# A change to a kernel

A Trainium2 kernel in raw Bass. Each change is traced through the code before it is run; then its result is given, and at the end why.

## The inputs

The reference program's inputs, by name, type and shape:

~~~text
L0_attn_x: float32 [8, 512, 128]
L0_attn_w_qkv: float32 [128, 3072]
L0_attn_w_out: float32 [1024, 128]
L0_attn_b_out: float32 [128]
L0_ffn_norm_gamma: float32 [128]
L0_ffn_slot_norm_gamma: float32 [128]
L0_ffn_slot_embeds: float32 [8, 64, 128]
L0_ffn_w1: float32 [8, 128, 512]
L0_ffn_b1: float32 [8, 512]
L0_ffn_w2: float32 [8, 512, 128]
L0_ffn_b2: float32 [8, 128]
L1_attn_w_kv_down: float32 [128, 128]
L1_attn_w_kv_up: float32 [128, 2048]
L1_attn_w_q: float32 [128, 1024]
L1_attn_w_out: float32 [1024, 128]
L1_ffn_gate_w: float32 [128, 8]
L1_ffn_w1: float32 [8, 128, 512]
L1_ffn_b1: float32 [8, 512]
L1_ffn_w2: float32 [8, 512, 128]
L1_ffn_b2: float32 [8, 128]
~~~

## The kernel

This version passes the check below. Parts that the changes do not touch are left out, as marked.

~~~python
from contextlib import ExitStack
import numpy as np
import concourse.bass as bass
from concourse import mybir
P = 128
B, T, D = 8, 512, 128
TT = T // P
NT = B * TT
H, DH = 16, 64
E_SLOT, S_SLOT = 8, 64
SLOTS = E_SLOT * S_SLOT
E_MOE, TOPK = 8, 2
HID = 512
HB = HID // P
# ... lines 15 to 20 left out
U32 = mybir.dt.uint32
AX = mybir.AxisListType.X
PAIRS = H // 2
N_PAIRS = B * PAIRS
HALF = B // 2
# ... lines 26 to 33 left out
class Core:
    def __init__(self, nc, ctx):
        self.nc, self.ctx, self.in_use = nc, ctx, []
        self.x = self.sb("x_tokens", [P, NT, D])
        self.ident = self.sb("ident", [P, P])
        self.tile_stats = self.sb("tile_stats", [P, NT, 6])
        self.early = self.sb("early", [P, 2, 2, HID])
# ... lines 41 to 48 left out
        self.biases = self.sb("biases", [P, E_MOE, HB + 1])
        self.sums = self.sb("sums", [P, B])
        self.st = stats_buffers(self, None, "st")
# ... lines 52 to 54 left out
        self.index = self.sb("index", [HALF, 2, 8], U32)
        self.bank = [ctx.enter_context(nc.psum_tensor(f"bank{i}", [P, 512], F32)) for i in range(8)]
    def sb(self, name, shape, dt=F32, ctx=None):
        return (ctx or self.ctx).enter_context(self.nc.sbuf_tensor(name, shape, dt))
    def sem(self, name):
        self.in_use.append(self.nc.alloc_semaphore(name=name))
        return self.in_use[-1]
# ... lines 62 to 65 left out
def start_at_one(engine, *semaphores):
    for s in semaphores:
        engine.sem_inc(s, 1)
class Links:
    def __init__(self, engine, semaphore):
        self.engine, self.semaphore, self.count = engine, semaphore, 0
    def __call__(self, ins):
        self.count += 1
# ... lines 74 to 81 stand in the diff
    link(nc.vector.tensor_tensor(a, even, odd, ALU.subtract))
    link(nc.vector.tensor_tensor(a, a, a, ALU.mult))
    link(nc.vector.tensor_tensor(var, bn[:, :, 2], bn[:, :, 5], ALU.add))
    link(nc.vector.tensor_scalar(var, var, 1.0 / D, None, ALU.mult))
    link(nc.vector.scalar_tensor_tensor(out=var, in0=a, scalar=0.25, in1=var, op0=ALU.mult, op1=ALU.add))
    if rms:
# ... lines 88 to 98 stand in the diff
def gate_logits(core, pe, g, to, s_lg):
    pe.matmul(to[0:HALF, 0:E_MOE], core.sums[:, HALF * g:HALF * (g + 1)], core.gate[:], start=True,
# ... lines 101 to 110 left out
def choose(core, dve, link, g, s_exp, s_ix):
# ... lines 112 to 116 left out
    nc.vector.max_index(core.index[:, g], best, prob).then_inc(s_ix, 1)
    dve.wait_ge(s_ix, 1)
ALL = slice(0, NT)
# ... lines 120 to 125 stand in the diff
            return core.sb(f"{pre}_{name}", shape, dt, ctx)
        self.pre, self.w, self.alibi, self.qk = pre, w, alibi, qk
        self.w_split = sb("w_split", [P, 3, 2, H * DH], F32R)
# ... lines 129 to 134 stand in the diff
def past(value):
    return not isinstance(value, int) or value > 0
def attend(core, att, xt_hi, xt_lo, rest):
    nc, x, ident, bank = core.nc, core.x, core.ident, core.bank
    pre, alibi, w_split = att.pre, att.alibi, att.w_split
    xs, ys, zs = bank[0:2], bank[2:4], bank[4:6]
# ... lines 141 to 145 left out
    with ExitStack() as ctx:
        def sb(name, shape, dt=F32):
            return core.sb(f"{pre}_{name}", shape, dt, ctx)
        def sem(name):
            return core.sem(f"{pre}a_{name}")
# ... lines 151 to 165 left out
        s_v, s_vc = sem("v_ready"), sem("v_copied")
        s_s, s_sh, s_e = sem("scores"), sem("shifted"), sem("exps")
# ... lines 168 to 170 left out
        s_stat, s_go = sem("stats"), sem("scores_seen")
        s_rel, s_wo = sem("rel_in"), sem("wo_in")
        if alibi:
# ... lines 174 to 189 stand in the diff
        def leads_at(b, k, slot):
            return alibi and b == B - 1 and k == slot
# ... lines 192 to 209 left out
        with nc.Block() as block:
            @block.sync
            def _(sp):
# ... lines 213 to 217 left out
                if rest[0] == 0:
                    sp.wait_ge(s_xl, 1)
                for j in range(TT):
                    tokens(0, j)
                if alibi:
                    sp.dma_start(bout[:], att.w["b_out"].rearrange("(o d) -> o d", o=1)
                                 .broadcast_to([P, D])).then_inc(s_bout, 16)
                sp.dma_start(wo[:], att.w["out"].rearrange("(n p) c -> p n c", p=P)).then_inc(s_wo, 16)
                with sp.Fori(1, B) as b:
# ... lines 227 to 232 stand in the diff
                    pool.wait_ge(s_bout, 16)
                    for j, b in enumerate(rest):
                        pool.wait_ge(s_xn, j + 1)
                        tiles = x[:, TT * b:TT * (b + 1)]
                        nc.gpsimd.tensor_tensor(tiles, tiles, bout[:, None, :].broadcast_to([P, TT, D]),
# ... lines 238 to 251 stand in the diff
                    if 2 <= j < 4:
                        pe.wait_ge(s_xl, j - 1)
# ... lines 254 to 257 left out
                    ins.then_inc(s_turned, 1)
                def project(b, k, i):
                    n, p = PAIRS * b + k, k % PAIRS
                    to, done = (xs[0], s_q) if i == 0 else (xs[1], s_k)
# ... lines 262 to 339 left out
                def sum_values(b, k):
                    n, p, ring = PAIRS * b + k, k % PAIRS, k % 2
                    pe.wait_ge(s_td, 2 * n + 2)
                    pe.wait_ge(s_ta, 3 * n + 3)
                    pe.wait_ge(s_vc, 8 * b + k // 4 * 4 + 4)
                    if not isinstance(n, int) or n + 2 < N_PAIRS:
                        pe.wait_ge(s_sh, 8 * (n + 2) + 7)
                    else:
                        pe.wait_ge(s_ac, n)
                    for j in range(TT):
                        for u in range(2):
                            at = PT_AT[u, j]
                            col = P * (p % 4) + DH * u
                            ins = pe.matmul(zs[0][DH * u:DH * u + DH, P * j:T], v[:, p // 4, j, col:col + DH],
                                            pt[:, ring, at:at + T - P * j], start=j == 0, stop=j == TT - 1)
                    ins.then_inc(s_a, 1)
# ... lines 356 to 366 left out
                def slot(b, k, work):
                    if "S" in work:
                        scores(b, k)
                    if "T" in work:
                        turn(b, k - 1, 0)
                        turn(b, k - 1, 1)
                    if "P" in work:
                        project(b, k + 1, 0)
                    if "T" in work:
                        turn(b, k - 1, 2)
                    if "P" in work:
                        project(b, k + 1, 1)
                    if "T" in work:
                        turn(b, k - 1, 3)
                    if "V" in work:
# ... lines 382 to 400 stand in the diff
                        for j in range(1 if rest[0] == 0 else 0, 2):
# ... lines 402 to 404 left out
                if rest[0] == 0:
                    turn_rest(0)
                    pe.wait_ge(s_xl, 1)
                slots(slot)
            @block.scalar
            def _(act):
# ... lines 411 to 420 left out
                def q_high(b, k):
                    act.wait_ge(s_q, PAIRS * b + k + 1)
                    nc.scalar.copy(q_pair[:, k % 2, 0], xs[0][:]).then_inc(s_qh, 1)
                def k_high(b, k):
                    act.wait_ge(s_k, PAIRS * b + k + 1)
                    nc.scalar.copy(k_pair[:, k % 2, 0], xs[1][:]).then_inc(s_kh, 1)
                def v_copy(b, k):
                    act.wait_ge(s_v, PAIRS * b + k + 3)
                    nc.scalar.copy(v[:, (k + 2) // 4 % 2, (k + 2) % 4], zs[1][:]).then_inc(s_vc, 1)
                def av_copy(b, k):
                    act.wait_ge(s_a, PAIRS * b + k + 1)
                    nc.scalar.copy(av_t[:], zs[0][:]).then_inc(s_ac, 1)
# ... lines 433 to 445 stand in the diff
                    rest_high(0)
# ... lines 447 to 452 stand in the diff
                        turn_copy(b, k - 1, 0)
                    if "S" in work:
                        exponential(b, k, 1)
                        exponential(b, k, 2)
                    if "T" in work:
                        turn_copy(b, k - 1, 1)
                    if "S" in work:
                        exponential(b, k, 3)
                    if "P" in work:
                        q_high(b, k + 1)
# ... lines 463 to 470 left out
                    if "T" in work:
# ... lines 472 to 487 stand in the diff
                            rest_high(j)
# ... lines 489 to 492 left out
            def _(dve):
# ... lines 494 to 533 left out
                def tile_stats(b, tiles):
                    dve.wait_ge(s_x, PAIRS * (b + 1))
                    for t in tiles:
                        tile = TT * b + t
                        nc.vector.bn_stats(core.tile_stats[:, tile], x[:, tile]).then_inc(s_stat, 1)
                def normed(j):
                    if j >= 2:
                        dve.wait_ge(s_turned, j - 1)
                    for t in range(TT):
                        tile = TT * rest[j] + t
# ... lines 544 to 563 stand in the diff
                                            xt_hi[:, rest[j]].bitcast(F32), ALU.subtract).then_inc(s_xl, 1)
# ... lines 565 to 575 left out
                def slot(b, k, work):
                    if leads_at(b, k, PAIRS):
                        dve.wait_ge(s_stat, TT * (B - 1))
                        norm_chain(core, dve, link, core.st, ready, s_var, s_root, 2, rms=True,
                                   meanwhile=lambda: turns_and_output(b, k))
# ... lines 581 to 586 left out
                    if "T" in work:
# ... lines 588 to 593 stand in the diff
                        turn_copy(b, k - 1, 4)
# ... lines 595 to 600 left out
                    if "S" in work:
# ... lines 602 to 619 stand in the diff
                        for j in range(1 if rest[0] == 0 else 0, 2):
# ... lines 621 to 623 left out
                    if alibi and isinstance(b, int) and b == 0 and k == 2:
                        dve.wait_ge(s_bias, HALF)
                slots(slot)
def refine_root(nc, link, y, v, a):
    link(nc.vector.tensor_tensor(a, y, y, ALU.mult))
    link(nc.vector.tensor_tensor(a, a, v, ALU.mult))
    link(nc.vector.tensor_scalar(a, a, -0.5, 1.5, ALU.mult, ALU.add))
    link(nc.vector.tensor_tensor(y, y, a, ALU.mult))
def slots_of_pair(pair):
    return pair[:].rearrange("p b t -> p (b t)").rearrange("p (e b s) -> p e b s", e=E_SLOT, b=B)
def soft_moe(core, pre, w, spare, att=None, att_in=()):
    nc, x = core.nc, core.x
    with ExitStack() as ctx:
        def sb(name, shape, dt=F32):
            return core.sb(f"{pre}_{name}", shape, dt, ctx)
# ... lines 639 to 657 left out
    nc, x, ident, bank = core.nc, core.x, core.ident, core.bank
# ... lines 659 to 661 left out
        def sb(name, shape, dt=F32):
            return core.sb(f"{pre}_{name}", shape, dt, ctx)
        def sem(name):
            return core.sem(f"{pre}d_{name}")
        st = core.st
# ... lines 667 to 678 left out
        s_stat, s_chain, s_var, s_root = sem("stats"), sem("chain"), sem("var"), sem("root")
# ... lines 680 to 729 left out
                        ins = nc.vector.tensor_scalar(z[:, s, t], x[:, k], st["mean"][:, k, None], st["rstd"][:, k, None],
                                                      ALU.subtract, ALU.mult)
# ... lines 732 to 831 left out
                def turn_tokens(b, s):
                    pe.wait_ge(s_z, b + 1)
                    if not isinstance(b, int) or b > 0:
                        pe.wait_ge(s_zl, b)
                    if not isinstance(b, int) or b > 2:
                        pe.wait_ge(s_slc, 1 + b - 3)
                    for t in range(TT):
                        ins = pe.transpose(turned[:, P * t:P * t + P], z[:, s, t], ident[:])
                    ins.then_inc(s_zm, 1)
# ... lines 841 to 911 left out
    nc, bank = core.nc, core.bank
# ... lines 913 to 915 left out
        def sb(name, shape, dt=F32):
            return core.sb(f"{pre}_{name}", shape, dt, ctx)
        def sem(name):
            return core.sem(f"{pre}e_{name}")
        w1, w2 = core.early[:, :, 0], core.early[:, :, 1]
# ... lines 921 to 926 left out
        s_w = [sem("expert0_in"), sem("expert1_in")]
# ... lines 928 to 974 left out
                def second_layer(e, u):
                    pe.wait_ge(s_w2l, e + 1)
                    if not isinstance(e, int) or e > 1:
                        pe.wait_ge(s_oc, e - 1)
                    for c in range(HB):
                        cols = slice(P * c, P * c + P)
                        pe.wait_ge(s_hh, HB * e + c + 1)
                        pe.matmul(out_t[u][:], w2_hi[:, u, cols], hid_hi[:, u, c], start=c == 0, stop=False)
                        pe.matmul(out_t[u][:], w2_lo[:, u, cols], hid_hi[:, u, c], start=False, stop=False)
                        pe.wait_ge(s_hl, HB * e + c + 1)
                        ins = pe.matmul(out_t[u][:], w2_hi[:, u, cols], hid_lo[:, u, c], start=False,
                                        stop=c == HB - 1)
                    ins.then_inc(s_o, 1)
# ... lines 988 to 1035 left out
    nc, x, ident, bank = core.nc, core.x, core.ident, core.bank
    turned, out, xt_bank = bank[0:3], bank[3:6], bank[6:8]
    xt_hi, xt_lo, w_split = core.pair_hi, core.pair_lo, att.w_split
    ST = SLOTS // P
    with ExitStack() as ctx:
        def sb(name, shape, dt=F32):
            return core.sb(f"{pre}_{name}", shape, dt, ctx)
        def sem(name):
            return core.sem(f"{pre}c_{name}")
        out_rows = sb("out_rows", [P, 3, ST, D])
        wq, wk = (core.early[:, i].rearrange("p a c -> p (a c)") for i in range(2))
        wv = sb("wv", [P, H * DH])
        q_scale = sb("q_scale", [P, H])
        bout = sb("bout", [P, D])
        st = stats_buffers(core, ctx, pre + "_first")
        xn = sb("xn", [P, HALF, TT, D])
        first_tiles = slice(0, TT * HALF)
# ... lines 1053 to 1056 left out
        s_stat, s_chain, s_var, s_root = sem("stats"), sem("chain"), sem("var"), sem("root")
        s_xn, s_turned, s_xh, s_xl = sem("xn_ready"), sem("x_turned"), sem("xt_hi"), sem("xt_lo")
        s_bias = sem("bias_added")
# ... lines 1060 to 1094 left out
                def turn_tokens(b):
                    pe.wait_ge(s_xn, b + 1)
                    if b >= 2:
                        pe.wait_ge(s_xl, b - 1)
                    for t in range(TT):
                        ins = pe.transpose(xt_bank[b % 2][:, P * t:P * t + P], xn[:, b, t], ident[:])
                    ins.then_inc(s_turned, 1)
# ... lines 1102 to 1131 left out
                def xt_high(b):
                    act.wait_ge(s_turned, b + 1)
                    nc.scalar.copy(xt_hi[:, b], xt_bank[b % 2][:]).then_inc(s_xh, 1)
# ... lines 1135 to 1161 left out
                        ins = nc.vector.tensor_scalar(xn[:, b, k % TT], x[:, k], st["mean"][:, k:k + 1],
                                                      st["rstd"][:, k:k + 1], ALU.subtract, ALU.mult)
                    ins.then_inc(s_xn, 1)
                def xt_low(b):
                    dve.wait_ge(s_xh, b + 1)
                    nc.vector.tensor_tensor(xt_lo[:, b], xt_bank[b % 2][:], xt_hi[:, b].bitcast(F32),
                                            ALU.subtract).then_inc(s_xl, 1)
# ... lines 1169 to 1189 left out
def combine_and_turn(core, pre, combine_t, expert_out, half_inv, att_in):
    nc, x, ident, bank = core.nc, core.x, core.ident, core.bank
    turned, out, xt_bank = bank[0:3], bank[3:6], bank[6:8]
    xt_hi, xt_lo = core.pair_hi, core.pair_lo
    ST = SLOTS // P
    with ExitStack() as ctx:
        def sb(name, shape, dt=F32):
            return core.sb(f"{pre}_{name}", shape, dt, ctx)
        def sem(name):
            return core.sem(f"{pre}c_{name}")
        out_rows = sb("out_rows", [P, 3, ST, D])
        xt_full = sb("xt_full", [P, 2, T])
        st = stats_buffers(core, ctx, pre + "_first")
        xn = sb("xn", [P, HALF, TT, D])
        first_tiles = slice(0, TT * HALF)
        s_t, s_tc, s_mix, s_x = sem("outs_turned"), sem("outs_copied"), sem("mixed"), sem("x_added")
        s_stat, s_chain, s_var, s_root = sem("stats"), sem("chain"), sem("var"), sem("root")
        s_xn, s_turned, s_xh, s_xl = sem("xn_ready"), sem("x_turned"), sem("xt_hi"), sem("xt_lo")
        s_sum = sem("summed")
        s_lg, s_neg, s_exp, s_ix = sem("logits"), sem("neg_max"), sem("exp"), sem("index")
        s_att = sem("attention_weights_in")
        with nc.Block() as block:
# ... lines 1212 to 1225 left out
                def turn_tokens(b):
                    pe.wait_ge(s_xn, b + 1)
                    if b >= 2:
                        pe.wait_ge(s_xl, b - 1)
                    for t in range(TT):
                        ins = pe.transpose(xt_bank[b % 2][:, P * t:P * t + P], xn[:, b, t], ident[:])
                    ins.then_inc(s_turned, 1)
# ... lines 1233 to 1263 left out
                def xt_high(b):
                    act.wait_ge(s_turned, b + 1)
                    nc.scalar.copy(xt_hi[:, b], xt_bank[b % 2][:]).then_inc(s_xh, 1)
                    if b >= 2:
                        act.wait_ge(s_sum, b - 1)
                    nc.scalar.activation(xt_full[:, b % 2], xt_bank[b % 2][:], ACT.Copy,
                                         accum_out=core.sums[:, b:b + 1]).then_inc(s_sum, 1)
# ... lines 1271 to 1281 left out
            def _(dve):
# ... lines 1283 to 1295 left out
                        ins = nc.vector.tensor_scalar(xn[:, b, k % TT], x[:, k], st["mean"][:, k:k + 1],
                                                      st["rstd"][:, k:k + 1], ALU.subtract, ALU.mult)
                    ins.then_inc(s_xn, 1)
                def xt_low(b):
                    dve.wait_ge(s_xh, b + 1)
                    dve.wait_ge(s_sum, b + 1)
                    nc.vector.tensor_tensor(xt_lo[:, b], xt_bank[b % 2][:], xt_hi[:, b].bitcast(F32),
                                            ALU.subtract).then_inc(s_xl, 1)
# ... lines 1304 to 1322 left out
                xt_low(3)
                shift_logits(core, dve, link, 0, xt_bank[0], s_lg, s_neg)
# ... lines 1325 to 1331 stand in the diff
    turned = bank[4:8]
    with ExitStack() as ctx:
        def sb(name, shape, dt=F32):
            return core.sb(f"{pre}_{name}", shape, dt, ctx)
# ... lines 1336 to 1342 stand in the diff
        xt_full = sb("xt_full", [P, 2, T])
        ones = sb("ones", [HALF, P])
        diag = sb("diag", [HALF, 2, TOPK, HALF])
        best, pair_sum, index = core.best, core.pair_sum, core.index
        s_chain, s_var, s_root = sem("chain"), sem("var"), sem("root")
        s_xn, s_t, s_ones = sem("xn_ready"), sem("turned"), sem("ones")
        s_sum, s_xh, s_xl = sem("summed"), sem("xt_hi"), sem("xt_lo")
        s_lg, s_neg, s_exp = sem("logits"), sem("neg_max"), sem("exp")
        s_ix, s_dg, s_mix, s_mixc, s_ch = sem("index"), sem("diag"), sem("mix"), sem("mix_copied"), sem("choice_in")
        if att is not None:
            wkd_t = sb("wkd_t", [P, P])
# ... lines 1354 to 1362 stand in the diff
        hid = sb("hid", [P, TOPK, HB, T])
        hid_hi = sb("hid_hi", [P, TOPK, HB, T], F32R)
        hid_lo = sb("hid_lo", [P, TOPK, HB, T], F32R)
        y_t = sb("y_t", [P, 2, T])
        s_w = [[sem(f"seq{s}_expert{k}_in") for k in range(TOPK)] for s in range(2)]
        s_bias = [sem("biases0_in"), sem("biases1_in")]
        s_w1h, s_w1l, s_w2h, s_w2l = sem("w1_hi"), sem("w1_lo"), sem("w2_hi"), sem("w2_lo")
        s_seen, s_stat = sem("w1_seen"), sem("stats")
# ... lines 1371 to 1382 left out
            last()
# ... lines 1384 to 1419 stand in the diff
                if out is not None:
                    with sp.Fori(0, B) as b:
                        sp.wait_ge(s_x, 2 + b + 1)
                        sp.dma_start(out[:, bass.ts(b, TT)], x[:, bass.ts(b, TT)]).then_inc(s_out, 16)
# ... lines 1424 to 1445 left out
            def _(pe):
                def turn_tokens(b):
                    j = b - HALF
                    pe.wait_ge(s_xn, j + 1)
                    if j == 3:
                        pe.wait_ge(s_mixc, 1)
                    for t in range(TT):
                        ins = pe.transpose(turned[j][:, P * t:P * t + P], xn[:, j, t], ident[:])
                    ins.then_inc(s_t, 1)
# ... lines 1455 to 1458 left out
                if att is not None:
                    pe.transpose(bank[0][:, 0:P], att.wkd, ident[:]).then_inc(s_kd, 1)
                    pe.wait_ge(s_kdt, 1)
                    for c in range(4):
                        up = (wk, att.wv)[c // 2]
                        pe.matmul(bank[c][:], wkd_t[:], up[:, T * (c % 2):T * (c % 2) + T], start=True,
# ... lines 1465 to 1473 stand in the diff
                    pe.wait_ge(s_w1l, j + 1)
# ... lines 1475 to 1482 left out
                def second_layer(b, s, k):
                    j = TOPK * b + k
                    pe.wait_ge(s_w2l, j + 1)
                    if k == 0 and not (isinstance(b, int) and b == 0):
                        pe.wait_ge(s_yc, b)
                    for c in range(HB):
                        pe.wait_ge(s_hh, HB * j + c + 1)
                        cols = slice(P * c, P * c + P)
                        pe.matmul(out_t[s][:], w2_hi[:, k, cols], hid_hi[:, k, c], start=k == 0 and c == 0,
                                  stop=False)
                        pe.matmul(out_t[s][:], w2_lo[:, k, cols], hid_hi[:, k, c], start=False, stop=False)
                        pe.wait_ge(s_hl, HB * j + c + 1)
                        ins = pe.matmul(out_t[s][:], w2_hi[:, k, cols], hid_lo[:, k, c], start=False,
                                        stop=k == 1 and c == HB - 1)
                    ins.then_inc(s_y, 1)
                def turn_back(b, s):
# ... lines 1499 to 1502 left out
                    for t in range(TT):
                        ins = pe.transpose(back[s][:, P * t:P * t + P], y_t[:, s, P * t:P * t + P], ident[:])
# ... lines 1505 to 1514 stand in the diff
                    first_layer(b, 0)
                    second_layer(b - 1, 1 - s, 1)
# ... lines 1517 to 1527 left out
            def _(act):
                def xt_high(b):
                    j = b - HALF
                    act.wait_ge(s_t, j + 1)
                    nc.scalar.copy(xt_hi[:, b], turned[j][:]).then_inc(s_xh, 1)
                    if j >= 2:
                        act.wait_ge(s_sum, j - 1)
                    nc.scalar.activation(xt_full[:, j % 2], turned[j][:], ACT.Copy,
                                         accum_out=sums[:, b:b + 1]).then_inc(s_sum, 1)
# ... lines 1537 to 1541 left out
                if att is not None:
                    act.wait_ge(s_kd, 1)
                    nc.scalar.copy(wkd_t[:], bank[0][:, 0:P]).then_inc(s_kdt, 1)
# ... lines 1545 to 1549 left out
                xt_high(HALF)
# ... lines 1551 to 1557 stand in the diff
                        act.wait_ge(s_y, j - 1)
                    if k == 0:
                        act.wait_ge(s_bias[s], loaded(b, s))
                    for c in range(HB + 1):
# ... lines 1562 to 1565 left out
                        if c > 0:
                            act.wait_ge(s_g, HB * j + c)
                            nc.scalar.copy(hid_hi[:, k, c - 1], hid[:, k, c - 1]).then_inc(s_hh, 1)
                def copy_out(b, s):
                    act.wait_ge(s_y, TOPK * (b + 1))
                    act.wait_ge(s_b2, b + 1)
                    act.wait_ge(s_bk, b + 1)
                    nc.scalar.activation(y_t[:, s], out_t[s][:], ACT.Identity, bias=b2_mix[:, s, 1:2],
# ... lines 1574 to 1579 stand in the diff
                        act.wait_ge(s_qs, 1)
                        nc.scalar.copy(att.w_split[:, 0, 0], wq).then_inc(s_wh, 1)
# ... lines 1582 to 1590 left out
            def _(dve):
# ... lines 1592 to 1594 left out
                        ins = nc.vector.tensor_scalar(xn[:, b - HALF, k % TT], x[:, k], st["mean"][:, k:k + 1],
                                                      st["rstd"][:, k:k + 1], ALU.subtract, ALU.mult)
                    ins.then_inc(s_xn, 1)
                def xt_low(b):
                    j = b - HALF
                    dve.wait_ge(s_xh, j + 1)
                    dve.wait_ge(s_sum, j + 1)
                    nc.vector.tensor_tensor(xt_lo[:, b], turned[j][:], xt_hi[:, b].bitcast(F32),
                                            ALU.subtract).then_inc(s_xl, 1)
# ... lines 1604 to 1622 left out
                xt_low(HALF)
# ... lines 1624 to 1630 stand in the diff
                    j = TOPK * b + k
                    flat = w2[:, s, k].rearrange("p c d -> p (c d)")
                    dve.wait_ge(s_w[s][k], loaded(b, s))
# ... lines 1634 to 1655 left out
                def add_out(b, s):
# ... lines 1657 to 1659 left out
                    if out is None:
                        dve.wait_ge(s_x, 2 + b + 1)
                        for t in range(TT):
                            k = TT * b + t
                            nc.vector.bn_stats(core.tile_stats[:, k], x[:, k]).then_inc(s_stat, 1)
# ... lines 1665 to 1670 stand in the diff
                    remainders(0, 1)
# ... lines 1672 to 1699 left out
    nc, ident, bank = core.nc, core.ident, core.bank
    gammas, emb_hi, emb_lo, b1_t, b2_t = core.gammas, core.emb_hi, core.emb_lo, core.b1_t, core.b2_t
    with ExitStack() as ctx:
        def sb(name, shape, dt=F32):
            return core.sb(f"l_{name}", shape, dt, ctx)
# ... lines 1705 to 1713 left out
        s_emb_in, s_ident, s_in, s_stat = core.sem("embeds_in"), core.sem("identity_in"), core.sem("inputs_in"), core.sem("x_stats")
# ... lines 1715 to 1737 left out
                def link(ins):
                    links[0] += 1
                    ins.then_inc(s_chain, 1)
                    dve.wait_ge(s_chain, links[0])
# ... lines 1742 to 1796 left out
def build(nc, a, out):
    with ExitStack() as ctx:
        core = Core(nc, ctx)
        as_tiles = "b (i p) d -> p (b i) d"
        soft = {k: a["L0_ffn_" + k] for k in
                ("norm_gamma", "slot_norm_gamma", "slot_embeds", "w1", "b1", "w2", "b2")}
        top = {k: a["L1_ffn_" + k] for k in ("gate_w", "w1", "b1", "w2", "b2")}
# ... lines 1804 to 1811 left out
        with ExitStack() as inner:
            wkd, wv = core.sb("a2_wkd", [P, P], ctx=inner), core.sb("a2_wv", [P, H * DH], ctx=inner)
            w_up = a["L1_attn_w_kv_up"]
            q_in, k_in = (core.early[:, i].rearrange("p a c -> p (a c)") for i in range(2))
            with ExitStack() as spare:
# ... lines 1817 to 1827 stand in the diff
        "distance": np.where(gap <= 0, gap, MASKED).astype(np.float32),
# ... lines 1829 to 1846 left out
~~~

## The check

Each version is built for the chip and then run in the instruction-level simulator with its race detector on. The run must end, and the outputs must be finite and agree with the reference within bounds. A version can fail by a data race, a semaphore race, a deadlock, NaN or inf, wrong values, a read of memory that it has not written, or a refusal by the build. The simulator fills memory that was never written with NaN and refuses most reads of bytes that still belong to an earlier tile.

## Change 1, to the kernel above

~~~diff
--- before.py
+++ after.py
@@ -74,8 +74,13 @@
         ins.then_inc(self.semaphore, 1)
         self.engine.wait_ge(self.semaphore, self.count)
 def norm_chain(core, dve, link, st, tiles, s_var, s_root, turn, rms=False, meanwhile=None):
+    norm_head(core, link, st, tiles, s_var, rms)
+    if meanwhile is not None:
+        meanwhile()
+    norm_tail(core, dve, link, st, tiles, s_root, turn)
+def norm_head(core, link, st, tiles, s_var, rms=False):
     nc, bn = core.nc, core.tile_stats[:, tiles]
-    mean, var, ve, a, rstd, root = (st[k][:, tiles] for k in ("mean", "var", "ve", "a", "rstd", "root"))
+    mean, var, ve, a = (st[k][:, tiles] for k in ("mean", "var", "ve", "a"))
     even, odd = bn[:, :, 1], bn[:, :, 4]
     link(nc.vector.tensor_tensor(mean, even, odd, ALU.add))
     link(nc.vector.tensor_scalar(mean, mean, 0.5, None, ALU.mult))
@@ -88,11 +93,11 @@
         nc.vector.tensor_scalar(ve, var, EPS * 1e-24 / D, None, ALU.max).then_inc(s_var, 1)
     else:
         nc.vector.tensor_scalar(ve, var, EPS, None, ALU.add).then_inc(s_var, 1)
-    if meanwhile is not None:
-        meanwhile()
+def norm_tail(core, dve, link, st, tiles, s_root, turn):
+    ve, a, rstd, root = (st[k][:, tiles] for k in ("ve", "a", "rstd", "root"))
     dve.wait_ge(s_root, turn)
-    link(nc.vector.reciprocal(rstd, root))
-    refine_root(nc, link, rstd, ve, a)
+    link(core.nc.vector.reciprocal(rstd, root))
+    refine_root(core.nc, link, rstd, ve, a)
 def norm_root(core, act, st, tiles, s_var, s_root, turn):
     act.wait_ge(s_var, turn)
     core.nc.scalar.activation(st["root"][:, tiles], st["ve"][:, tiles], ACT.Sqrt).then_inc(s_root, 1)
@@ -120,6 +125,29 @@
 def stats_buffers(core, ctx, pre):
     st = {k: core.sb(f"{pre}_{k}", [P, NT], ctx=ctx) for k in ("mean", "var", "ve", "a", "rstd", "root")}
     return st
+class Lent:
+    def __init__(self, core, ctx):
+        def sb(name, shape, dt=F32):
+            return core.sb(f"lent_{name}", shape, dt, ctx)
+        self.w1 = sb("w1", [P, 2, TOPK, HID])
+        self.w2 = sb("w2", [P, 2, TOPK, HB, D])
+        self.bias = sb("bias", [P, 2, TOPK, HB + 1])
+        self.choice = sb("choice", [1, B * 8], U32)
+        self.s_first = [core.nc.alloc_semaphore(name=f"first_expert{k}_in") for k in range(TOPK)]
+        self.s_first_bias = core.nc.alloc_semaphore(name="first_biases_in")
+def load_choice(core, sp, lent, g, s_ch, count):
+    to = lent.choice[0:1, 8 * HALF * g:8 * HALF * (g + 1)].rearrange("o (b k) -> o b k", b=HALF)
+    sp.dma_start(to, core.index[:, g]).then_inc(s_ch, 16)
+    sp.wait_ge(s_ch, 16 * count)
+def experts_of(sp, lent, b):
+    return [sp.value_load(lent.choice[0:1, bass.ds(8 * b + k, 1)], min_val=0, max_val=E_MOE - 1) for k in range(TOPK)]
+def load_weights(sp, lent, w, experts, s, done):
+    for k, e in enumerate(experts):
+        sp.dma_start(lent.w1[:, s, k], w["w1"][e]).then_inc(done[k], 16)
+        sp.dma_start(lent.w2[:, s, k], w["w2"][e].rearrange("(k p) d -> p k d", p=P)).then_inc(done[k], 16)
+def load_biases(core, sp, lent, experts, s, done):
+    for k, e in enumerate(experts):
+        sp.dma_start(lent.bias[:, s, k], core.biases[:, e]).then_inc(done, 16)
 class Attention:
     def __init__(self, core, ctx, pre, w, alibi, qk):
         def sb(name, shape, dt=F32):
@@ -129,6 +157,7 @@
         if not alibi:
             self.kv = sb("kv", [P, 2, H * DH])
         self.wkd, self.wv = w.get("wkd"), w.get("wv")
+        self.lent, self.top = w.get("lent"), w.get("top")
 def attention(core, att):
     attend(core, att, core.pair_hi, core.pair_lo, range(HALF if att.alibi else 0, B))
     core.end_phase()
@@ -174,16 +203,22 @@
             bout = sb("bout", [P, D])
             s_bout = sem("bout_in")
         st = stats_buffers(core, ctx, pre + "_rest")
-        xn = sb("xn", [P, 2, TT, D])
+        if alibi:
+            xn = sb("xn", [P, 2, TT, D])
+        else:
+            xn = core.early.rearrange("p u a (t d) -> p (u a) t d", d=D)
         rest_tiles = slice(TT * rest[0], NT)
         s_chain, s_var, s_root = sem("chain"), sem("var"), sem("root")
         s_xn, s_turned, s_xh, s_xl = sem("xn_ready"), sem("x_turned"), sem("xt_hi"), sem("xt_lo")
         s_bias = sem("bias_added")
         route = not alibi
         if route:
-            xt_full = sb("xt_full", [P, 2, T])
+            xt_full = att.wv.rearrange("p (u t) -> p u t", t=T)
             s_sum, s_lg, s_neg, s_exp, s_ix = sem("summed"), sem("logits"), sem("neg_max"), sem("exp"), sem("index")
-        after = (B, B + 1, B + 2, B + 3)
+            s_ch = sem("choice_in")
+        first_tiles = slice(0, TT * HALF)
+        NORMED_AT = tuple((HALF, k) for k in range(7, 11)) + tuple((HALF + 1, k) for k in range(5, 9))
+        after_bank = (zs[1], zs[1], xs[0], xs[1])
         ready = slice(0, TT * (B - 1))
         def ends_at(b, k, slot):
             return route and isinstance(b, int) and b == B - 1 and k == slot
@@ -227,6 +262,12 @@
                     for j in range(TT):
                         sp.wait_ge(s_v, PAIRS * b - 3 + j)
                         tokens(b, j)
+                if route:
+                    sp.wait_ge(s_ix, 1)
+                    load_choice(core, sp, att.lent, 0, s_ch, 1)
+                    experts = experts_of(sp, att.lent, 0)
+                    load_weights(sp, att.lent, att.top, experts, 0, att.lent.s_first)
+                    load_biases(core, sp, att.lent, experts, 0, att.lent.s_first_bias)
             @block.gpsimd
             def _(pool):
                 if alibi:
@@ -238,14 +279,16 @@
                                                 ALU.add).then_inc(s_bias, 1)
             @block.tensor
             def _(pe):
-                def turn_after(j):
-                    pe.wait_ge(s_xn, j + 1)
-                    if j >= B + 2:
-                        pe.wait_ge(s_xl, j - 1)
-                    else:
+                def turn_after(b):
+                    pe.wait_ge(s_xn, B + b + 1)
+                    if b == 0:
+                        pe.wait_ge(s_vc, N_PAIRS)
+                    if b == 1:
+                        pe.wait_ge(s_xl, B + 1)
+                    if b >= 2:
                         pe.wait_ge(s_sh, 8 * N_PAIRS)
                     for t in range(TT):
-                        ins = pe.transpose(xs[j % 2][:, P * t:P * t + P], xn[:, j % 2, t], ident[:])
+                        ins = pe.transpose(after_bank[b][:, P * t:P * t + P], xn[:, b, t], ident[:])
                     ins.then_inc(s_turned, 1)
                 def turn_rest(j):
                     pe.wait_ge(s_xn, j + 1)
@@ -382,19 +425,21 @@
                         values(b, k)
                     if "T" in work:
                         turn(b, k - 1, 4)
-                    if ends_at(b, k, PAIRS + 1):
-                        turn_after(after[0])
-                        turn_after(after[1])
                     if "O" in work:
                         output(b, k - 3)
-                    if "A" in work:
-                        sum_values(b, k - 2)
-                    if ends_at(b, k, PAIRS + 2):
-                        turn_after(after[2])
-                        turn_after(after[3])
+                    if ends_at(b, k, PAIRS + 1):
                         pe.wait_ge(s_ta, 3 * N_PAIRS)
                         pe.wait_ge(s_sum, HALF)
                         gate_logits(core, pe, 0, ys[0], s_lg)
+                    if "A" in work:
+                        sum_values(b, k - 2)
+                    if ends_at(b, k, PAIRS - 2):
+                        turn_after(0)
+                    if ends_at(b, k, PAIRS - 1):
+                        turn_after(1)
+                    if ends_at(b, k, PAIRS):
+                        turn_after(2)
+                        turn_after(3)
                     if isinstance(b, int) and b == 0 and k == 2:
                         pe.wait_ge(s_wo, 16)
                     if isinstance(b, int) and b == -1 and k == PAIRS - 1:
@@ -433,13 +478,12 @@
                 def rest_high(j):
                     act.wait_ge(s_turned, j + 1)
                     nc.scalar.copy(xt_hi[:, rest[j]], (turn0, turn1)[j % 2][:]).then_inc(s_xh, 1)
-                def after_high(j):
-                    b = j - B
-                    act.wait_ge(s_turned, j + 1)
-                    nc.scalar.copy(xt_hi[:, b], xs[j % 2][:]).then_inc(s_xh, 1)
+                def after_high(b):
+                    act.wait_ge(s_turned, B + b + 1)
+                    nc.scalar.copy(xt_hi[:, b], after_bank[b][:]).then_inc(s_xh, 1)
                     if b >= 2:
                         act.wait_ge(s_sum, b - 1)
-                    nc.scalar.activation(xt_full[:, b % 2], xs[j % 2][:], ACT.Copy,
+                    nc.scalar.activation(xt_full[:, b % 2], after_bank[b][:], ACT.Copy,
                                          accum_out=core.sums[:, b:b + 1]).then_inc(s_sum, 1)
                 norm_root(core, act, st, rest_tiles, s_var, s_root, 1)
                 if rest[0] == 0:
@@ -447,6 +491,8 @@
                 def slot(b, k, work):
                     if "O" in work:
                         av_copy(b, k - 3)
+                    if route and (b, k) == (HALF, 6):
+                        norm_root(core, act, st, first_tiles, s_var, s_root, 2)
                     if "S" in work:
                         exponential(b, k, 0)
                     if "T" in work:
@@ -472,16 +518,16 @@
                         turn_copy(b, k - 1, 3)
                     if "V" in work:
                         v_copy(b, k)
-                    if ends_at(b, k, PAIRS):
-                        norm_root(core, act, st, slice(0, TT * HALF), s_var, s_root, 2)
                     if leads_at(b, k, PAIRS):
                         norm_root(core, act, core.st, ready, s_var, s_root, 2)
+                    if ends_at(b, k, PAIRS - 2):
+                        after_high(0)
+                    if ends_at(b, k, PAIRS - 1):
+                        after_high(1)
+                    if ends_at(b, k, PAIRS):
+                        after_high(2)
+                        after_high(3)
                     if ends_at(b, k, PAIRS + 1):
-                        after_high(after[0])
-                        after_high(after[1])
-                    if ends_at(b, k, PAIRS + 2):
-                        after_high(after[2])
-                        after_high(after[3])
                         gate_exp(core, act, 0, s_neg, s_exp)
                     if isinstance(b, int) and b == -1 and k == PAIRS - 1:
                         for j in range(1 if rest[0] == 0 else 0, 2):
@@ -544,20 +590,32 @@
                         ins = nc.vector.tensor_scalar(xn[:, j % 2, t], x[:, tile], st["mean"][:, tile:tile + 1],
                                                       st["rstd"][:, tile:tile + 1], ALU.subtract, ALU.mult)
                     ins.then_inc(s_xn, 1)
-                def normed_after(j):
-                    if j >= B + 2:
-                        dve.wait_ge(s_turned, j - 1)
-                    for t in range(TT):
-                        tile = TT * (j - B) + t
-                        ins = nc.vector.tensor_scalar(xn[:, j % 2, t], x[:, tile], st["mean"][:, tile:tile + 1],
+                def normed_after(b, tiles):
+                    for t in tiles:
+                        tile = TT * b + t
+                        ins = nc.vector.tensor_scalar(xn[:, b, t], x[:, tile], st["mean"][:, tile:tile + 1],
                                                       st["rstd"][:, tile:tile + 1], ALU.subtract, ALU.mult)
-                    ins.then_inc(s_xn, 1)
-                def low_after(j):
-                    b = j - B
-                    dve.wait_ge(s_xh, j + 1)
+                    if tiles[-1] == TT - 1:
+                        ins.then_inc(s_xn, 1)
+                def low_after(b):
+                    dve.wait_ge(s_xh, B + b + 1)
                     dve.wait_ge(s_sum, b + 1)
-                    nc.vector.tensor_tensor(xt_lo[:, b], xs[j % 2][:], xt_hi[:, b].bitcast(F32),
+                    nc.vector.tensor_tensor(xt_lo[:, b], after_bank[b][:], xt_hi[:, b].bitcast(F32),
                                             ALU.subtract).then_inc(s_xl, 1)
+                def ahead(b, k):
+                    if (b, k) == (HALF, 5):
+                        dve.wait_ge(s_stat, TT * HALF)
+                        dve.wait_ge(s_turned, len(rest))
+                        norm_head(core, link, st, first_tiles, s_var)
+                    if (b, k) == (HALF, 6):
+                        norm_tail(core, dve, link, st, first_tiles, s_root, 2)
+                    if (b, k) in NORMED_AT:
+                        i = NORMED_AT.index((b, k))
+                        normed_after(i // 2, (2 * (i % 2), 2 * (i % 2) + 1))
+                    if (b, k) == (B - 1, PAIRS - 1):
+                        low_after(0)
+                    if (b, k) == (B - 1, PAIRS):
+                        low_after(1)
                 def rest_low(j):
                     dve.wait_ge(s_xh, j + 1)
                     nc.vector.tensor_tensor(xt_lo[:, rest[j]], (turn0, turn1)[j % 2][:],
@@ -588,6 +646,8 @@
                         turn_copy(b, k - 1, 2)
                     if b >= 1 and k in (3, 4):
                         tile_stats(b - 1, (2 * k - 6, 2 * k - 5))
+                    if route:
+                        ahead(b, k)
                     if "P" in work:
                         q_low(b, k + 1)
                     if "T" in work:
@@ -602,18 +662,9 @@
                         invert(b, k)
                         scale(b, k)
                     if ends_at(b, k, PAIRS):
-                        dve.wait_ge(s_stat, TT * HALF)
-                        norm_chain(core, dve, link, st, slice(0, TT * HALF), s_var, s_root, 2)
-                        normed_after(after[0])
-                        normed_after(after[1])
+                        low_after(2)
+                        low_after(3)
                     if ends_at(b, k, PAIRS + 1):
-                        normed_after(after[2])
-                        low_after(after[0])
-                        normed_after(after[3])
-                        low_after(after[1])
-                    if ends_at(b, k, PAIRS + 2):
-                        low_after(after[2])
-                        low_after(after[3])
                         shift_logits(core, dve, link, 0, ys[0], s_lg, s_neg)
                         choose(core, dve, link, 0, s_exp, s_ix)
                     if isinstance(b, int) and b == -1 and k == PAIRS - 1:
@@ -1325,7 +1376,7 @@
                 add(HALF + 3)
                 stats(HALF + 3)
                 choose(core, dve, link, 0, s_exp, s_ix)
-def top_moe(core, pre, w, att=None, out=None):
+def top_moe(core, pre, w, lent, att=None, out=None):
     nc, x, ident, bank = core.nc, core.x, core.ident, core.bank
     hidden, out_t, back = bank[0:4], bank[4:6], bank[6:8]
     xt_hi, xt_lo, biases, sums = core.pair_hi, core.pair_lo, core.biases, core.sums
@@ -1336,7 +1387,6 @@
         def sem(name):
             return core.sem(f"{pre}x_{name}")
         mix = sb("mix", [P, TOPK * B])
-        choice = sb("choice", [1, B * 8], U32)
         st = stats_buffers(core, ctx, pre + "_st")
         tiles = slice(TT * HALF, NT)
         xn = sb("xn", [P, HALF, TT, D])
@@ -1354,9 +1404,8 @@
             wq, wk = (core.early[:, i].rearrange("p a c -> p (a c)") for i in range(2))
             s_kd, s_kdt, s_kv = sem("kd_turned"), sem("kd_copied"), sem("kv_multiplied")
             s_full, s_wh, s_qs = sem("kv_copied"), sem("weights_hi"), sem("q_scaled")
-        w1 = sb("w1", [P, 2, TOPK, HID])
-        w2 = sb("w2", [P, 2, TOPK, HB, D])
-        bias = sb("bias", [P, 2, TOPK, HB + 1])
+        w1, w2, bias = lent.w1, lent.w2, lent.bias
+        ready = att is None
         w1_hi, w1_lo = sb("w1_hi", [P, TOPK, HID], F32R), sb("w1_lo", [P, TOPK, HID], F32R)
         w2_hi, w2_lo = sb("w2_hi", [P, TOPK, HB * D], F32R), sb("w2_lo", [P, TOPK, HB * D], F32R)
         b2_mix = sb("b2_mix", [P, 2, 2])
@@ -1384,36 +1433,29 @@
         with nc.Block() as block:
             @block.sync
             def _(sp):
-                def experts_of(b):
-                    return [sp.value_load(choice[0:1, bass.ds(8 * b + k, 1)], min_val=0, max_val=E_MOE - 1)
-                            for k in range(TOPK)]
-                def load_weights(experts, s):
-                    for k, e in enumerate(experts):
-                        sp.dma_start(w1[:, s, k], w["w1"][e]).then_inc(s_w[s][k], 16)
-                        sp.dma_start(w2[:, s, k], w["w2"][e].rearrange("(k p) d -> p k d", p=P)).then_inc(s_w[s][k], 16)
-                def load_biases(experts, s):
-                    for k, e in enumerate(experts):
-                        sp.dma_start(bias[:, s, k], biases[:, e]).then_inc(s_bias[s], 16)
-                def choice_of(g):
-                    sp.dma_start(choice[0:1, 8 * HALF * g:8 * HALF * (g + 1)].rearrange("o (b k) -> o b k", b=HALF),
-                                 index[:, g]).then_inc(s_ch, 16)
-                    sp.wait_ge(s_ch, 16 * (g + 1))
                 def refill(b, s):
-                    experts = experts_of(b)
+                    experts = experts_of(sp, lent, b)
                     sp.wait_ge(s_w1l, TOPK * (b - 1))
                     sp.wait_ge(s_w2l, TOPK * (b - 1))
-                    load_weights(experts, s)
+                    load_weights(sp, lent, w, experts, s, s_w[s])
                     sp.wait_ge(s_yc, b)
-                    load_biases(experts, s)
-                choice_of(0)
-                for b in range(2):
-                    experts = experts_of(b)
-                    load_weights(experts, b)
-                    load_biases(experts, b)
+                    load_biases(core, sp, lent, experts, s, s_bias[s])
+                if ready:
+                    for k in range(TOPK):
+                        sp.wait_ge(lent.s_first[k], 32)
+                        sp.sem_inc(s_w[0][k], 32)
+                    sp.wait_ge(lent.s_first_bias, 16 * TOPK)
+                    sp.sem_inc(s_bias[0], 16 * TOPK)
+                else:
+                    load_choice(core, sp, lent, 0, s_ch, 1)
+                for b in range(1 if ready else 0, 2):
+                    experts = experts_of(sp, lent, b)
+                    load_weights(sp, lent, w, experts, b, s_w[b])
+                    load_biases(core, sp, lent, experts, b, s_bias[b])
                 refill(2, 0)
                 refill(3, 1)
                 sp.wait_ge(s_ix, 1)
-                choice_of(1)
+                load_choice(core, sp, lent, 1, s_ch, 1 if ready else 2)
                 with sp.Fori(2, B // 2) as i:
                     for s in range(2):
                         refill(2 * i + s, s)
@@ -1465,9 +1507,9 @@
                                   stop=True).then_inc(s_kv, 1)
                 pe.wait_ge(s_ones, 1)
                 spread(0)
-                for b in range(HALF, B - 1):
-                    turn_tokens(b)
-                if att is not None:
+                if not ready:
+                    for b in range(HALF, B - 1):
+                        turn_tokens(b)
                     pe.wait_ge(s_full, 4)
                 def first_layer(b, k):
                     j = TOPK * b + k
@@ -1505,10 +1547,14 @@
                     ins.then_inc(s_bk, 1)
                 def first():
                     first_layer(0, 0)
+                    if ready:
+                        for b in range(HALF, B - 1):
+                            turn_tokens(b)
                     turn_tokens(B - 1)
                     first_layer(0, 1)
+                    pe.wait_ge(s_xl, 2 if ready else HALF)
+                    second_layer(0, 0, 0)
                     pe.wait_ge(s_xl, HALF)
-                    second_layer(0, 0, 0)
                     pe.wait_ge(s_sum, HALF)
                     gate_logits(core, pe, 1, bank[7], s_lg)
                 def step(b, s):
@@ -1551,7 +1597,8 @@
                 if att is not None:
                     kv_copy(3)
                 xt_high(HALF + 1)
-                xt_high(HALF + 2)
+                if not ready:
+                    xt_high(HALF + 2)
                 def gelus(b, s, k):
                     j = TOPK * b + k
                     if not isinstance(b, int) or b > 0:
@@ -1574,6 +1621,8 @@
                                          scale=1.0).then_inc(s_yc, 1)
                 def first():
                     gelus(0, 0, 0)
+                    if ready:
+                        xt_high(B - 2)
                     xt_high(B - 1)
                     gelus(0, 0, 1)
                     if att is not None:
@@ -1624,7 +1673,8 @@
                 normed(HALF + 2)
                 xt_low(HALF + 1)
                 normed(HALF + 3)
-                xt_low(HALF + 2)
+                if not ready:
+                    xt_low(HALF + 2)
                 def weight_of(b, k):
                     return mix[:, bass.ds(B * k + b, 1)]
                 def split_w2(b, s, k):
@@ -1665,6 +1715,8 @@
                 def first():
                     split_w2(0, 0, 0)
                     remainders(0, 0)
+                    if ready:
+                        xt_low(B - 2)
                     xt_low(B - 1)
                     split_w2(0, 0, 1)
                     mix_b2(0, 0)
@@ -1817,11 +1869,12 @@
                 soft_moe(core, "s2", soft, core.sb("s2_spare", [P, 2, 2, H * DH], F32R, spare),
                          att_in=((wkd[:], a["L1_attn_w_kv_down"]), (k_in, w_up[:, 0:H * DH]),
                                  (wv[:], w_up[:, H * DH:2 * H * DH]), (q_in, a["L1_attn_w_q"])))
+            lent = Lent(core, inner)
             att = Attention(core, inner, "a2", {"out": a["L1_attn_w_out"], "rel": a["causal"], "wkd": wkd[:],
-                                                "wv": wv[:]}, False, None)
-            top_moe(core, "t1", top, att)
+                                                "wv": wv[:], "lent": lent, "top": top}, False, None)
+            top_moe(core, "t1", top, lent, att)
             attention(core, att)
-        top_moe(core, "t2", top, out=out.rearrange(as_tiles, p=P))
+            top_moe(core, "t2", top, lent, out=out.rearrange(as_tiles, p=P))
 def constants():
     gap = np.arange(T)[None, :] - (T - P) - np.arange(P)[:, None]
     return {
~~~

### Trace

1. Hunks in order.
   - `norm_chain` is split into `norm_head` and `norm_tail`, with the same instructions.
   - New `Lent` holds w1, w2, bias, choice and three semaphores taken outside `core.sem`. The load helpers are new.
   - `Attention` gains `lent` and `top`.
   - `attend`: `xn` for the routed call becomes a view of `core.early`, and `xt_full` a view of `att.wv`. `after_bank` is (zs[1], zs[1], xs[0], xs[1]). `s_ch` and `NORMED_AT` are added.
   - Sync prefetches the choice, the weights and the biases of sequence 0.
   - PE, ACT and DVE move the routing turns to slots 6, 7 and 8 of batch 7, and the gate to slot 9. DVE gets `ahead`.
   - `top_moe` takes `lent`. `ready` is true for t2 and reorders the turns there.
   - `build` puts t2 inside `inner`.

2. Norm split. The head ends in the increment of `s_var`; the tail starts with `dve.wait_ge(s_root, turn)`, as before. `norm_tail` uses `core.nc` and receives `dve`. The alibi caller with `meanwhile` keeps its order. Closed.

3. Shapes. `core.early` is [P,2,2,512], and `p u a (t d) -> p (u a) t d` with d=128 gives [P,4,4,128], so `xn[:, b, t]` is legal for b 0..3 and `xn[:, j % 2, t]` for the rest. `att.wv` is [P,1024], viewed as [P,2,512]. Both are fp32 SBUF, legal for DVE and ACT writes and PE reads. Early's previous readers (wq, wk) and wv's printed reader `up = (wk, att.wv)[c // 2]` sit in t1, one phase earlier. Any read inside the left-out lines of `attend` cannot be seen.

4. Does DVE reach the new places? `ahead` compares (b, k) with integers: (4,5), (4,6), (4,7..10), (5,5..8), (7,7), (7,8). A loop register for b, or a k range 0..7, would skip them and PE would wait on `s_xn` for ever. `slots(slot)` is called with no engine, while the printed loops are `sp.Fori`; `if b >= 1 and k in (3, 4)` and `b == B - 1` in `leads_at` use b as a Python integer. Batch 7 reaches k=10 in the old code, and batch 0 has its own k=2 case, which fits 3..10 for each batch. The body of `slots` is left out; the printed lines favour an unrolled walk.

5. Are statistics ready at (4,5)? `tile_stats(3, ...)` runs at (4,3) and (4,4), making s_stat 16, which meets `dve.wait_ge(s_stat, TT * HALF)`. x of batch 3 needs s_x 32, with output(3,7) already issued by then. `s_turned >= 8` protects xn slots 0 and 1 from the rest's transposes; where rest 2..7 are turned is left out. s_var becomes 2, ACT's `norm_root` at (4,6) answers, DVE's tail waits s_root 2. No cycle: ACT needs only DVE's slot 5.

6. `NORMED_AT` by hand: indices 0,1 give batch 0 tiles (0,1),(2,3); 2,3 give batch 1; 4,5 batch 2; 6,7 batch 3. `s_xn` rises only when the last tile is 3, giving 9, 10, 11, 12. PE waits `B + b + 1`: 9..12. Counts agree. The increment covers the second pair; could the first pair be unfinished? They are earlier instructions on DVE, whose queue is strict FIFO, a slot or more before.

7. Bank 5 (`zs[1]`). Last value tile: `v_copy` waits s_v 8*7+5+3 = 64 at (7,5), so s_vc reaches 64 there. `turn_after(0)` at (7,6) waits 64. Is some other user of bank 5 still alive? Sum goes to zs[0]; output's bank is left out. The old turn_after at slot 9 preceded output there with xs, so output is not in xs. Not provable from print.

8. Batch 1 in the same bank. `turn_after(1)` at (7,7) waits s_xl 9, from `low_after(0)`, which itself waits s_xh 9 and s_sum 1. Both ACT reads and the DVE read are over. DVE does this at (7,7) early, needing ACT's and PE's end of slot 6. PE's slot 6 has `sum_values(7,4)`, n=60, waiting s_sh 8*62+7 = 503, made in DVE slot 6. No cycle.

9. Banks 0 and 1 at (7,8). Last project is at slot 6, and `s_sh >= 512` comes from DVE's slot 7, after the low parts of q and k. Closed by `pe.wait_ge(s_sh, 8 * N_PAIRS)`. xt_full: `after_high(2)` waits s_sum 1, `after_high(3)` waits 2; the two slots are rewritten after their own completions. `low_after(1)` at DVE (7,8) waits ACT slot 7 end; PE slot 7 end needs sum 61 with s_sh 511, DVE slot 7. It runs.

10. xt_hi[0..3] overwritten while batch 7 is running: projections now read batch 7, and the turn that frees ACT is a later PE instruction than batch 0's reads; the Trainium skill's TensorE page says matmuls complete in program order. Sync's token loads wrote batches earlier and are waited by their consumers in unseen lines.

11. Gate at slot 9. T of pair 63 was slot 8, so s_ta 192 is reached by ACT slot 8. The remaining output(7,7) at slot 10 must not touch ys[0] before shift_logits; its bank is left out, as in step 7. ACT's gate_exp and DVE's choose are both slot 9 and wait only on each other in turn.

12. Prefetch. Sync waits s_ix 1, then the choice DMA, then 16. Each k gets two DMAs, 32 on `s_first[k]`, and 2*16 on the bias semaphore; t2 waits 32 and 32. These semaphores are not in `in_use`, so the phase end's clearing does not see them by that list. lent slot 0 was last read in t1. `lent.choice` first half is written in a2 and read for batch 1 in t2; group 1 waits 16*1 on the fresh t2 `s_ch`. Agrees.

13. `sp.sem_inc(s_w[0][k], 32)`: the DMA skill page says to dedicate a semaphore and have it 0 at first DMA use. Here the first DMA on it, in `refill(2, 0)`, meets 32. Does a count go wrong? That refill waits s_w1l 2 and s_w2l 2, and the old first load left 32 as well, so `loaded` keeps its numbers and full multiples of 16 are what is waited. An ordered increment, no mixed completion. Whether a tool refuses it is not printed.

14. t2 order. PE: spread, first_layer(0,0) on banks 0..3, turns 4..7, first_layer(0,1), s_xl 2, second_layer into bank 4, then s_xl 4. Bank 4 holds turned[0], freed at s_xl 1. ACT: xt_high(4), (5), gelus, xt_high(6), (7), gelus. DVE: low 4, normed 6, low 5, normed 7, split_w2, remainders, lows 6,7. Turn 7 needs s_xn 4, given after xt_low(5), which needs s_t 2: issued earlier. second_layer needs s_w2l 1 and s_hl, both before xt_low(6). A cycle would need w1's split behind xt_low(4) or xt_high(4); its engine is left out. `first()` on DVE prints only w2's split, which leans to another engine.

15. Space. t2 gains what t1 already holds, so it is no larger. a2 gains 8192+8192+80+256 bytes and gives back 4096+4096, about 8.5 KB; the total cannot be formed.

16. No fault is proved. The riskiest new access is the transpose into bank 5 at (7,6), closed for the printed user by `pe.wait_ge(s_vc, N_PAIRS)`. The remaining doubt is a hang if the unseen walk over slots or w1's split differs from what the printed lines imply. The forecast is a pass.

Verdict before the run: it passes the check (chance of passing: 70 in 100).

### Result

The version failed with a data race.

~~~text
PsumBankConflict: PSUM bank conflict (core 0): PE WRITE(bank5) and the earlier DVE READ(bank5) both use PSUM bank 5, partitions 0-31, and nothing orders them: the earlier instruction is DVE instruction #4979 and engine PE is only synchronized with DVE instructions through #4978.
Prior Instruction I-28467 : DVE TENSOR_TENSOR_REDUCE_ADD_MIN out=[dt.float32@a2_prob_set+2304:[[5120, 128], [1, 256]], dt.float32@a2_neg_max_set+7:[[16, 128], [1, 1]]] in=[dt.float32@bank5_set:[[512, 128], [1, 256]], dt.float32@a2_rel_set+256:[[512, 128], [1, 256]], 300000000000000000000000000000000000000, -1] isa_opcode=174 verify=True op_name=TENSOR_TENSOR_REDUCE_ADD_MIN rd1_en=True subdim=0 shape=CustomDveShape.TTSS imm2=0.0 row=2 perf_max=0 stateful=False 
Current Instruction I-23308 :  PE Matmult wait:S[a2a_v_copied]>=64 out=[dt.float32@bank5_set:[[512, 128], [1, 128]]] in=[dt.float32@ident_set:[[128, 128], [1, 128]], dt.float32@early_set:[[2048, 128], [1, 128]]] start_tensor_calc=True stop_tensor_calc=True is_transpose=True tile_size=(128, 128) tile_position=(0, 0) 
~~~

## Trying a fix

DVE #4979 reads bank 5 and writes neg_max row 7; PE is synchronized only through #4978 when `turn_after(0)` transposes there. So `zs[1]` also likely holds each pair's eighth score block. At (7,6), `sum_values(7, 4)` waits for s_sh 8*62+7 = 503, one short of 504; `pe.wait_ge(s_vc, N_PAIRS)` covers only values. The early turn into `zs[1]` set it off. Waiting for 504 is insufficient: `scores(7, 7)` likely rewrites bank 5 before `low_after(0)`. A repair can start batch 0 after s_sh 512, at slot 7's end, and move its low part and batch 1 to slot 8, avoiding a wait cycle. The gate moved likewise ahead of `sum_values(7, 7)`, losing its s_td 128 wait; if `ys[0]` likely takes DVE-copied turns, that wait is needed.

~~~diff
--- before.py
+++ after.py
@@ -284,4 +284,5 @@
                     if b == 0:
                         pe.wait_ge(s_vc, N_PAIRS)
+                        pe.wait_ge(s_sh, 8 * N_PAIRS)
                     if b == 1:
                         pe.wait_ge(s_xl, B + 1)
@@ -430,13 +431,13 @@
                     if ends_at(b, k, PAIRS + 1):
                         pe.wait_ge(s_ta, 3 * N_PAIRS)
+                        pe.wait_ge(s_td, 2 * N_PAIRS)
                         pe.wait_ge(s_sum, HALF)
                         gate_logits(core, pe, 0, ys[0], s_lg)
                     if "A" in work:
                         sum_values(b, k - 2)
-                    if ends_at(b, k, PAIRS - 2):
+                    if ends_at(b, k, PAIRS - 1):
                         turn_after(0)
-                    if ends_at(b, k, PAIRS - 1):
+                    if ends_at(b, k, PAIRS):
                         turn_after(1)
-                    if ends_at(b, k, PAIRS):
                         turn_after(2)
                         turn_after(3)
@@ -521,9 +522,8 @@
                     if leads_at(b, k, PAIRS):
                         norm_root(core, act, core.st, ready, s_var, s_root, 2)
-                    if ends_at(b, k, PAIRS - 2):
+                    if ends_at(b, k, PAIRS - 1):
                         after_high(0)
-                    if ends_at(b, k, PAIRS - 1):
+                    if ends_at(b, k, PAIRS):
                         after_high(1)
-                    if ends_at(b, k, PAIRS):
                         after_high(2)
                         after_high(3)
@@ -613,8 +613,6 @@
                         i = NORMED_AT.index((b, k))
                         normed_after(i // 2, (2 * (i % 2), 2 * (i % 2) + 1))
-                    if (b, k) == (B - 1, PAIRS - 1):
+                    if (b, k) == (B - 1, PAIRS):
                         low_after(0)
-                    if (b, k) == (B - 1, PAIRS):
-                        low_after(1)
                 def rest_low(j):
                     dve.wait_ge(s_xh, j + 1)
@@ -663,4 +661,5 @@
                         scale(b, k)
                     if ends_at(b, k, PAIRS):
+                        low_after(1)
                         low_after(2)
                         low_after(3)
~~~

Count 512 puts the last score read before the first transpose into bank 5, and no later scores follow. At slot 7's end PE already needs 511, so DVE's remaining shift suffices. Batch 1 waits for `low_after(0)` in DVE's slot 8, whose own waits need only slot 7 work. Semaphore totals and space are unchanged. The remaining risk is a fault hidden behind this one, in the left-out output code or in the second expert phase; a pass is more likely than not. Chance of passing: 72 in 100.

The patched version passed the check.

The run confirms that count 512 and the moved turns remove the conflict without a deadlock; the patched version was not run on a chip. "writes neg_max row 7" should read column 7. The fault is cured. The `s_td` wait rests on a guess at left-out lines, was not tested alone and may be more order than needed. The overlap at slot 6 is given up; the `s_sh` wait for `b >= 2` is now redundant.

## Why change 1 failed

The rule comes from the Trainium skill's PSUM page: a TensorE write and a VectorE read of one bank and quadrant need a semaphore between them, whichever addresses they touch. The page describes an unarbitrated collision with wrong reads and status 1004, so results on a chip could be wrong. Before the change the routing turns used only `xs`, from slot 9 on, behind the full shift count.

The trace in hindsight. Step 7 stopped short. It asked for another user of bank 5, considered `sum_values` and the output, and never asked where the eight score tiles per pair live. It left the answer as "Not provable from print", and the forecast then went on as if the value copy were the bank's last use.

Step 8 computed the clue, "waits s_sh 8*62+7 = 503", but used it only to look for a cycle. `sum_values` writes `zs[0]`, so a wait for seven of eight shifts suggests that the seventh tile uses `zs[0]` and the eighth another bank, with `zs[1]` the natural candidate.

Step 8 also counted only the reads of batch 0's turn, two on ACT and one on DVE, and did not place `scores(7, 7)`, which opens slot 7 and likely writes bank 5 between the two turns. No run tested that hazard alone; the patched version removes it by making the first turn at the end of slot 7, after those scores and their shifts.

Step 11 found the gate safe by `s_ta` without asking what its move ahead of `sum_values(7, 7)` dropped, the `s_td` wait for 128. Whether `ys[0]` needs that wait rests on left-out lines. Step 16's "closed for the printed user" is true of the value copy alone. It named a hang as the remaining doubt, when the users of bank 5 that step 7 could not see were still open.

To carry over. When a PSUM write moves to an earlier slot or another bank, find every other read or write of that bank before the new place, and up to the last read of the new data, and compare the exact count each wait gives. A neighbouring wait for 7 of 8 steps does not by itself order the eighth, and it hints that the eighth may use another bank.
